# A change to a kernel

A Trainium2 kernel in Tile for eight cores. Each change is traced through the code before it is run; then its result is given, and at the end why.

## The inputs

From the reference program:

~~~python
kernel_name = 'mk_seq_postln_d1_jaxref_r8_7fd003'
~~~

The reference program's inputs, by name, type and shape, before any split over the cores:

~~~text
L0_attn_x: bfloat16 [8, 256, 128]
L0_ffn_wqkv: bfloat16 [2, 128, 1536]
L0_ffn_q_scale: bfloat16 [2, 64]
L0_ffn_k_scale: bfloat16 [2, 64]
L0_ffn_wo: bfloat16 [2, 512, 128]
L0_ffn_ln_g: bfloat16 [2, 128]
L0_ffn_ln_b: bfloat16 [2, 128]
L0_ffn_w1: bfloat16 [2, 128, 682]
L0_ffn_b1: bfloat16 [2, 682]
L0_ffn_w2: bfloat16 [2, 341, 128]
L0_ffn_b2: bfloat16 [2, 128]
~~~

## The kernel

This version passes the check below.

~~~python
import math
from contextlib import ExitStack
import ml_dtypes
import numpy as np
import concourse.bass as bass
from concourse import mybir
F32 = mybir.dt.float32
BF = mybir.dt.bfloat16
ALU = mybir.AluOpType
ACT = mybir.ActivationFunctionType
AX = mybir.AxisListType
NEG = -1.0e30
LN_EPS = 1e-5
SS_SCALE = float(2.0**20)
R_BACK = float(2.0**10)
R_CLIP = 1e12 / R_BACK
LN_EXP_SET = "natural_log_exp_and_others"
GELU_SET = "gelu_and_others"
CT1 = 136
def input_shard_spec():
    return {"L0_attn_x": (("core_a", "core_b", "hbm"), None, None)}
def _consts():
    p = np.arange(128)
    ident = np.eye(128, dtype=np.float32)
    m0 = np.where((p[None, :] <= p[:, None]) & (p[:, None] - p[None, :] <= 64), 0.0, NEG)
    m1 = np.full((128, 128), NEG)
    for q in range(64):
        for c in range(64):
            if c <= q:
                m1[q, c] = 0.0
                m1[64 + q, 64 + c] = 0.0
            if c >= q:
                m1[q, 64 + c] = 0.0
                m1[64 + q, c] = 0.0
    cen = ident - 1.0 / 128.0
    ones_mean = np.full((128, 128), 1.0 / 128.0)
    mask4 = np.zeros((128, 4))
    mask4[p, (p // 8) % 4] = 1.0
    ind = np.zeros((128, 2))
    ind[:64, 0] = 1.0
    ind[64:, 1] = 1.0
    one = np.ones((128, 2))
    itop, ibot = ident.copy(), ident.copy()
    itop[64:] = 0.0
    ibot[:64] = 0.0
    pack = [ident, mask4, ind, one, m0, m0.T, m1, m1.T, cen, ones_mean, itop, ibot]
    names = ["ident", "mask4", "ind", "one", "m0", "mt0", "m1", "mt1", "cen", "mean", "itop", "ibot"]
    for n, a in (("m0", m0), ("mt0", m0.T), ("m1", m1), ("mt1", m1.T)):
        pack.append(np.concatenate([a[64:], a[:64]]))
        names.append(n + "x")
    offs, o = {}, 0
    for n, a in zip(names, pack):
        offs[n] = (o, a.shape[1])
        o += a.shape[1]
    arr = np.concatenate(pack, axis=1).astype(ml_dtypes.bfloat16)
    n = 256
    dh = 64
    half = np.arange(0, dh, 2, dtype=np.float64)
    inv = 1.0 / 10000.0 ** (half / dh)
    t = np.arange(n, dtype=np.float64)
    fr = t[:, None] * inv[None, :]
    base = (half + 0.4 * dh) / (1.4 * dh)
    sc = base[None, :] ** ((t - n // 2) / 32.0)[:, None]
    cos, sin = np.cos(fr), np.sin(fr)
    tab = np.zeros((2, 128, 2, 2, 64))
    for s, f in ((0, sc * 8.0), (1, 1.0 / sc)):
        f = f * R_BACK
        c2 = np.concatenate([cos * f, cos * f], axis=1)
        s2 = np.concatenate([sin * f, -sin * f], axis=1)
        tab[:, :, 0, s, :] = c2.reshape(2, 128, 64)
        tab[:, :, 1, s, :] = s2.reshape(2, 128, 64)
    tab = tab.transpose(1, 0, 2, 3, 4).reshape(128, 512).astype(np.float32)
    return arr, offs, tab
def kernel(tc, ins, outs):
    nc = tc.nc
    E = mybir.EngineType
    with ExitStack() as st:
        sb = st.enter_context(tc.tile_pool(name="sb", bufs=1))
        wk = st.enter_context(tc.tile_pool(name="wk", bufs=2))
        ps = st.enter_context(tc.tile_pool(name="ps", bufs=8, space=bass.MemoryType.PSUM))
        st.enter_context(tc.manual_schedule(engines={E.PE, E.Activation, E.DVE, E.Pool, E.SP}))
        every = sb.tile([128, 8, 2, 128], BF, name="every")
        cc = st.enter_context(tc.collective(replica_groups=[list(range(8))], shared_outs=[every[:]], sems=2))
        _body(tc, nc, sb, wk, ps, cc, every, ins, outs)
def _body(tc, nc, sb, wk, ps, cc, every, ins, outs):
    x_in = ins["L0_attn_x"]
    wqkv_in, wo_in = ins["L0_ffn_wqkv"], ins["L0_ffn_wo"]
    w1_in, w2_in = ins["L0_ffn_w1"], ins["L0_ffn_w2"]
    carr, offs, tabarr = _consts()
    cdram = nc.inline_tensor(carr, name="consts_bf")
    tdram = nc.inline_tensor(tabarr, name="rope_tab")
    def bank(shape, dt=F32):
        return ps.tile(shape, dt, name="bank")
    V, S, G, T = nc.vector, nc.scalar, nc.gpsimd, nc.tensor
    mm = T.matmul
    acc = dict(start=False, stop=True, skip_group_check=True)
    ct1 = sb.tile([128, CT1], BF, name="ct1")
    ct2 = sb.tile([128, carr.shape[1] - CT1], BF, name="ct2")
    xt = sb.tile([128, 2, 128], BF, name="xt")
    nc.scalar.dma_start(out=ct1[:], in_=cdram[:, 0:CT1])
    nc.sync.dma_start(out=xt[:], in_=x_in[0].rearrange("(p two) d -> p two d", two=2))
    S.preload_act_table_set(LN_EXP_SET)
    def C(n):
        o, w = offs[n]
        return ct1[:, o : o + w] if o < CT1 else ct2[:, o - CT1 : o - CT1 + w]
    ident = C("ident")
    W, WO, W1, W2 = [], [], [], []
    for l in range(2):
        W.append(sb.tile([128, 3, 8, 64], BF, name=f"wqkv{l}"))
        WO.append(sb.tile([128, 4, 128], BF, name=f"wo{l}"))
        W1.append(sb.tile([128, 2, 384], BF, name=f"w1_{l}"))
        W2.append(sb.tile([128, 3, 128], BF, name=f"w2_{l}"))
    tabf = sb.tile([128, 512], F32, name="tabf")
    qsk = sb.tile([128, 2, 2, 64], BF, name="qsk")
    lnr = sb.tile([128, 2, 2], BF, name="lnr")
    b1r = sb.tile([128, 2, 2, 3], BF, name="b1r")
    xv = sb.tile([128, 16, 9], BF, name="xv")
    H = [sb.tile([128, 257], BF, name=f"h{l}") for l in range(2)]
    OT = [sb.tile([128, 4, 257], BF, name=f"ot{l}") for l in range(2)]
    U = [sb.tile([128, 3, 257], BF, name=f"u{l}") for l in range(2)]
    epst = sb.tile([128, 1], F32, name="epst")
    mhalf = sb.tile([128, 1], F32, name="mhalf")
    G.memset(mhalf[:], -0.5)
    V.memset(epst[:], LN_EPS)
    G.memset(xv[:], 1.0)
    G.memset(H[0][:, 0:1], 0.0)
    G.memset(H[0][0:64, 256:257], 0.0)
    G.memset(b1r[64:128, :, 0, 2:3], 0.125)
    G.memset(b1r[64:128, :, 1, 2:3], 8.0)
    for l in range(2):
        G.memset(W1[l][:, :, 341:384], 0.0)
        G.memset(W2[l][:, 2, :], 0.0)
        G.memset(OT[l][:, :, 0:1], 0.0)
        G.memset(U[l][:, :, 0:1], 0.0)
    nc.sync.dma_start(out=tabf[:], in_=tdram[:, :])
    for s, nm in ((0, "L0_ffn_q_scale"), (1, "L0_ffn_k_scale")):
        nc.sync.dma_start(out=qsk[:, :, s, :], in_=ins[nm][:, :].unsqueeze(0).to_broadcast([128, 2, 64]))
    nc.sync.dma_start(out=W[0][:].rearrange("p s h d -> p (s h d)"), in_=wqkv_in[0])
    nc.sync.dma_start(out=ct2[:], in_=cdram[:, CT1:])
    for l in range(2):
        if l:
            nc.sync.dma_start(out=W[l][:].rearrange("p s h d -> p (s h d)"), in_=wqkv_in[l])
        for g in range(2):
            nc.sync.dma_start(
                out=WO[l][64 * g : 64 * g + 64, :, :],
                in_=wo_in[l, 256 * g : 256 * g + 256, :].rearrange("(i d) m -> d i m", d=64),
            )
        nc.sync.dma_start(out=W1[l][:, :, 0:341], in_=w1_in[l].rearrange("p (s c) -> p s c", s=2))
        if not l:
            for k, nm in enumerate(("L0_ffn_ln_g", "L0_ffn_ln_b")):
                nc.sync.dma_start(out=lnr[:, k, :], in_=ins[nm][:, :].rearrange("l p -> p l"))
            for k in range(4):
                b1 = ins["L0_ffn_b1"][k // 2, 341 * (k % 2) : 341 * (k % 2) + 341]
                nc.sync.dma_start(out=b1r[:, k // 2, k % 2, 0:2], in_=b1[0:256].rearrange("(c p) -> p c", p=128))
                nc.sync.dma_start(out=b1r[0:85, k // 2, k % 2, 2:3], in_=b1[256:341].unsqueeze(1))
        nc.sync.dma_start(out=W2[l][:, 0:2, :], in_=w2_in[l, 0:256, :].rearrange("(c p) m -> p c m", p=128))
        nc.sync.dma_start(out=W2[l][0:85, 2, :], in_=w2_in[l, 256:341, :])
        nc.sync.dma_start(out=W2[l][85:86, 2, :], in_=ins["L0_ffn_b2"][l : l + 1, :])
    junk = sb.tile([128, 512], BF, name="junk")
    V.memset(junk[:], 0.0)
    def warm(b, n, w):
        for _ in range(n):
            mm(b, junk[:, 0:128], junk[:, 0:w], start=True, stop=True)
    def ln_stats(src_ap, tag, rows=slice(0, 128)):
        stt = wk.tile([128, 6], F32, name="bst_" + tag)
        V.bn_stats(stt[rows], src_ap)
        mv = wk.tile([128, 2], F32, name="bmv_" + tag)
        V.bn_aggr(mv[rows], stt[rows])
        r = wk.tile([128, 1], F32, name="rs_" + tag)
        lv = wk.tile([128, 1], F32, name="lv_" + tag)
        S.activation(lv[rows], mv[rows, 1:2], ACT.Ln, bias=epst[rows])
        S.activation(r[rows], lv[rows], ACT.Exp, scale=-0.5)
        return mv, r
    def ln_apply(src_ap, out_ap, st, rows=slice(0, 128)):
        mv, r = st
        V.tensor_scalar(out_ap, src_ap, mv[rows, 0:1], r[rows], op0=ALU.subtract, op1=ALU.mult)
    lnc = sb.tile([128, 2], F32, name="lnc")
    RS, B1C = [None, None], [None, None]
    def prep_bias():
        pb = bank([128, 2, 2, 3])
        for l in range(2):
            for k in range(6):
                cs = slice(128 * (k % 3), 128 * (k % 3) + 128)
                col = pb[:, l, k // 3, k % 3 : k % 3 + 1]
                mm(col, W1[l][:, k // 3, cs], lnr[:, 1, l : l + 1], start=True, stop=True)
        b1c = sb.tile([128, 2, 2, 3], BF, name="b1c")
        V.tensor_tensor(b1c[:], pb[:], b1r[:], op=ALU.add)
        for l in range(2):
            B1C[l] = b1c[:, l]
    def prep_rs(l):
        rs = sb.tile([128, 8], F32, name=f"wors{l}")
        V.tensor_reduce(rs[:], WO[l][:].rearrange("p i (f m) -> p (i f) m", f=2), axis=AX.X, op=ALU.add)
        V.tensor_scalar(rs[:], rs[:], -1.0 / 128.0, None, op0=ALU.mult)
        RS[l] = rs
    x0 = sb.tile([128, 2, 128], BF, name="x0")
    xTs = sb.tile([128, 128], BF, name="xTs")
    xm4 = sb.tile([128, 4, 128], BF, name="xm4")
    pxT = [bank([128, 128]), bank([128, 128])]
    warm(pxT[0][:], 19, 128)
    for b in pxT:
        mm(b[:], xt[:, 0, :], ident, start=True, stop=True)
    lna = ln_stats(xt[:, 1, :], "a")
    S.activation(xTs[:], pxT[0][:], ACT.Copy)
    V.tensor_tensor(
        xm4[:],
        pxT[1][:].unsqueeze(1).to_broadcast([128, 4, 128]),
        C("mask4").unsqueeze(2).to_broadcast([128, 4, 128]),
        op=ALU.mult,
    )
    ln_apply(xt[:, 1, :], x0[:, 1, :], lna)
    S.activation(xv[:, :, 0:8], xt[:, 0, :].rearrange("p (h e) -> p h e", h=16), ACT.Copy)
    sc0 = 1.0 / math.sqrt(8.0)
    negm0 = sb.tile([128, 16], BF, name="negm0")
    P0 = sb.tile([128, 16, 64], BF, name="P0")
    sbk = []
    for rg in range(4):
        b = bank([128, 4, 64])
        sbk.append(b)
        if rg == 0:
            warm(b[:, 0:2, :], 8, 128)
        r = slice(32 * rg, 32 * rg + 32)
        for sg in range(2):
            c = slice(64 * sg, 64 * sg + 64)
            mm(b[c, :, :], xTs[r, c], xm4[r, :, c], start=True, stop=True, tile_position=(32 * rg, 64 * sg))
    po = bank([128, 16, 9])
    warm(po[:].rearrange("p h e -> p (h e)")[:, 0:128], 6, 128)
    for rg in range(4):
        V.tensor_reduce(negm0[:, 4 * rg : 4 * rg + 4], sbk[rg][:], axis=AX.X, op=ALU.max, negate=True)
    def s0_max(rg):
        for sg in range(2):
            c = slice(64 * sg, 64 * sg + 64)
            for j in range(4):
                k = 4 * rg + j
                mm(sbk[rg][c, j, :], negm0[c, k : k + 1].to_broadcast([64, 64]), ident[c, c], **acc)
        S.activation(P0[:, 4 * rg : 4 * rg + 4, :], sbk[rg][:], ACT.Exp, scale=sc0)
    def s0_pv(rg):
        for h in range(4 * rg, 4 * rg + 4):
            for sg in range(2):
                c = slice(64 * sg, 64 * sg + 64)
                mm(po[c, h, :], P0[c, h, :], xv[c, h, :], start=True, stop=True)
    s0_max(0)
    s0_max(1)
    for rg in range(4):
        if rg + 2 < 4:
            s0_max(rg + 2)
        s0_pv(rg)
    rd0 = sb.tile([128, 16], F32, name="rd0")
    V.reciprocal(rd0[:], po[:, :, 8])
    a0 = sb.tile([128, 16, 8], F32, name="a0")
    V.tensor_tensor(a0[:], po[:, :, 0:8], rd0[:].unsqueeze(2).to_broadcast([128, 16, 8]), op=ALU.mult)
    r0 = sb.tile([128, 128], F32, name="r0")
    V.tensor_tensor(r0[:], a0[:].rearrange("p h e -> p (h e)"), xt[:, 0, :], op=ALU.add)
    lnb = ln_stats(r0[:], "b")
    ln_apply(r0[:], x0[:, 0, :], lnb)
    pT0 = [bank([128, 2, 128]), bank([128, 2, 128])]
    warm(pT0[0][:, 0, :], 42, 128)
    for b in pT0:
        for par in (1, 0):
            mm(b[:, par, :], x0[:, par, :], ident, start=True, stop=True)
    pv = [b[:].rearrange("p r i -> p i r") for b in pT0]
    S.activation(H[0][0:64, 0:256].rearrange("p (i r) -> p i r", r=2), pv[0][0:64], ACT.Copy)
    V.tensor_copy(H[0][64:128, 1:257].rearrange("p (i r) -> p i r", r=2), pv[1][64:128])
    tab, WOC = [None] * 2, [None] * 2
    def prep_tab(l):
        tb = sb.tile([128, 2, 2, 8, 64], BF, name=f"tab{l}")
        tab[l] = tb
        for t in range(2):
            for ab in range(2):
                o = 128 * (2 * t + ab)
                G.tensor_tensor(
                    tb[:, t, ab].rearrange("p (i s) d -> p i (s d)", s=2),
                    tabf[:, o : o + 128].unsqueeze(1).to_broadcast([128, 4, 128]),
                    qsk[:, l, :, :].rearrange("p s d -> p (s d)").unsqueeze(1).to_broadcast([128, 4, 128]),
                    op=ALU.mult,
                )
    def prep_wo(l):
        woc = sb.tile([128, 4, 2, 128], BF, name=f"woc{l}")
        rsv = RS[l][:].rearrange("p (i f) -> p i f", f=2)
        for f in range(2):
            same = slice(64 * f, 64 * f + 64)
            other = slice(64 - 64 * f, 128 - 64 * f)
            sbc = rsv[:, :, f : f + 1].to_broadcast([128, 4, 64])
            G.tensor_tensor(woc[:, :, f, same], WO[l][:, :, same], sbc, op=ALU.add)
            G.tensor_copy(woc[:, :, f, other], sbc)
        WOC[l] = woc
    QK, VT, RAB = {}, {}, {}
    def qkv(l):
        Hl, Wl, tb = H[l], W[l], tab[l]
        hT = [Hl[:, 128 * t : 128 * t + 128] for t in range(2)]
        AB = [wk.tile([128, 2, 4, 2, 2, 64], BF, name="AB") for t in range(2)]
        rrs = [wk.tile([128, 16], F32, name=f"rr{t}") for t in range(2)]
        lns = [wk.tile([128, 16], F32, name=f"lns{t}") for t in range(2)]
        sqs, pss, pqk = {}, {}, {}
        def proj_t(t, g):
            pqT = bank([128, 4, 128])
            if (l, t, g) == (0, 0, 0):
                warm(pqT[:, 0, :], 4, 128)
            for c in range(4):
                s, h = c % 2, 4 * g + 2 * (c // 2)
                mm(pqT[:, c, :], Wl[:, s, h : h + 2, :].rearrange("p h d -> p (h d)"), hT[t], start=True, stop=True)
            sqs[t, g] = pqT
        def square(t, g):
            sq = wk.tile([128, 4, 128], BF, name=f"sq{g}")
            S.activation(sq[:], sqs[t, g][:], ACT.Square)
            sqs[t, g] = sq
        def values(t):
            pvv = bank([128, 512])
            mm(pvv[:], hT[t], Wl[:, 2, :, :], start=True, stop=True)
            v = wk.tile([128, 8, 64], BF, name=f"v{t}")
            VT[t] = v
            return v[:].rearrange("p h d -> p (h d)"), pvv[:]
        def proj(t, g):
            p = bank([128, 8, 64])
            mm(
                p[:].rearrange("p (h s) d -> p h s d", s=2),
                hT[t],
                Wl[:, 0:2, 4 * g : 4 * g + 4, :].rearrange("p s h d -> p h s d"),
                start=True,
                stop=True,
            )
            pqk[t, g] = p
        def sums(t, g):
            if t not in pss:
                pss[t] = bank([128, 16])
            for c in range(4):
                k = 8 * g + 4 * (c // 2) + c % 2
                mm(pss[t][:, k : k + 3 : 2], sqs[t, g][:, c, :], C("ind"), start=True, stop=True)
        def ln(t, ks):
            S.activation(lns[t][:, ks], pss[t][:, ks], ACT.Ln, scale=SS_SCALE)
        def ex(t, ks):
            S.activation(rrs[t][:, ks], lns[t][:, ks], ACT.Exp, scale=-0.5)
        def norm(t, g):
            qn = wk.tile([128, 8, 64], BF, name=f"qn{g}")
            r = rrs[t][:, 8 * g : 8 * g + 8].unsqueeze(2).to_broadcast([128, 8, 64])
            V.scalar_tensor_tensor(qn[:], r, R_CLIP, pqk[t, g][:], op0=ALU.min, op1=ALU.mult)
            pqk[t, g] = qn
        def rot(t, g, eng):
            qn = pqk[t, g]
            A = AB[t][:, 0, :, :, g, :].rearrange("p i s d -> p (i s) d")
            B = AB[t][:, 1, :, :, g, :].rearrange("p i s (f e) -> p (i s) f e", f=2)
            halves = lambda a: a.rearrange("p k (f e) -> p k f e", f=2)
            V.tensor_tensor(A, qn[:], tb[:, t, 0], op=ALU.mult)
            for e, k in eng:
                e.tensor_tensor(B[:, k, ::-1, :], halves(qn[:])[:, k], halves(tb[:, t, 1])[:, k], op=ALU.mult)
        g0, g1 = slice(0, 8), slice(8, 16)
        proj_t(0, 0)
        proj_t(0, 1)
        square(0, 0)
        square(0, 1)
        yield
        va = values(0)
        V.tensor_copy(*va)
        proj(0, 0)
        sums(0, 0)
        ln(0, g0)
        ex(0, g0)
        proj_t(1, 0)
        sums(0, 1)
        ln(0, g1)
        ex(0, g1)
        proj_t(1, 1)
        square(1, 0)
        square(1, 1)
        proj(0, 1)
        vb = values(1)
        proj(1, 0)
        sums(1, 0)
        ln(1, g0)
        ex(1, g0)
        proj(1, 1)
        sums(1, 1)
        ln(1, g1)
        ex(1, g1)
        S.activation(*vb, ACT.Copy)
        vm = wk.tile([128, 8, 64], BF, name="vmix")
        VT["mix"] = vm
        G.tensor_copy(vm[64:128], VT[0][64:128])
        norm(0, 0)
        norm(0, 1)
        rot(0, 0, [(G, slice(0, 8))])
        rot(0, 1, [(G, slice(0, 4)), (V, slice(4, 8))])
        norm(1, 0)
        norm(1, 1)
        rot(1, 0, [(G, slice(0, 8))])
        rot(1, 1, [(V, slice(0, 8))])
        G.tensor_copy(vm[0:64], VT[1][0:64])
        RAB.update({0: AB[0], 1: AB[1]})
        yield
    def attention(l, t):
        c0 = 128 * t
        AB = RAB[t]
        v, vm = VT[t], VT["mix"]
        grs = [slice(0, 64), slice(64, 128)]
        def masked(name):
            bs = [bank([128, 4, 128]) for _ in range(2)]
            for c, cr in enumerate(grs):
                for g, gr in enumerate(grs):
                    m = C(name if c == g else name + "x")[gr]
                    rhs = m.unsqueeze(1).to_broadcast([64, 4, 128])
                    mm(bs[g][cr], ident[gr, gr], rhs, start=True, stop=True, tile_position=(64 * g, 64 * c))
            return bs
        pSs = masked(f"m{t}")
        yield
        qk = wk.tile([128, 4, 2, 128], BF, name=f"qk{t}")
        QK[t] = qk
        prs = [bank([128, 8, 64]) for _ in range(2)]
        if t == 1:
            warm(prs[0][:].rearrange("p k n -> p (k n)"), 2, 512)
            yield
        for ab in range(2):
            for k in range(8):
                lhs = AB[:, ab, k // 2, k % 2].rearrange("p g d -> p (g d)")
                for r, rr in enumerate(grs):
                    first = dict(start=True, stop=True) if ab + k == 0 else acc
                    mm(prs[r][:, k, :], lhs[rr], ident[rr, rr], **first)
            if ab == 1:
                for r, rr in enumerate(grs):
                    dst = qk[:, :, :, rr].rearrange("p i s n -> p (i s) n")
                    if (t, r) == (1, 1):
                        V.tensor_copy(dst, prs[r][:])
                    else:
                        S.activation(dst, prs[r][:], ACT.Copy)
            yield
        k0 = QK[0]
        negm = wk.tile([128, 8], BF, name="negm")
        nk = 128 if t == 0 else 64
        for i in range(4):
            for g, gr in enumerate(grs):
                mm(pSs[g][:, i, 0:nk], qk[gr, i, 0, :], qk[gr, i, 1, 0:nk], **acc)
        for i in range(4):
            for g, gr in enumerate(grs):
                if t == 1:
                    mm(pSs[g][0:64, i, 64:128], qk[gr, i, 0, 0:64], k0[gr, i, 1, 64:128], **acc)
                    mm(pSs[g][64:128, i, 64:128], qk[gr, i, 0, 64:128], qk[gr, i, 1, 64:128], **acc)
        for g in range(2):
            pS = pSs[g]
            V.tensor_reduce(negm[:, 4 * g : 4 * g + 4], pS[:], axis=AX.X, op=ALU.max, negate=True)
            yield
        pSTs = masked(f"mt{t}")
        yield
        for i in range(4):
            if t == 0:
                for g, gr in enumerate(grs):
                    mm(pSTs[g][:, i, :], qk[gr, i, 1, :], qk[gr, i, 0, :], **acc)
            else:
                for g, gr in enumerate(grs):
                    mm(pSTs[g][0:64, i, :], qk[gr, i, 1, 0:64], qk[gr, i, 0, :], **acc)
                    mm(pSTs[g][64:128, i, 0:64], k0[gr, i, 1, 64:128], qk[gr, i, 0, 0:64], **acc)
                for g, gr in enumerate(grs):
                    mm(pSTs[g][64:128, i, 64:128], qk[gr, i, 1, 64:128], qk[gr, i, 0, 64:128], **acc)
        yield
        PT = []
        for g in range(2):
            for i in range(4):
                k = 4 * g + i
                mm(pSTs[g][:, i, :], negm[:, k : k + 1].to_broadcast([128, 128]), ident, **acc)
            pt = wk.tile([128, 4, 128], BF, name=f"pt{g}")
            S.activation(pt[:], pSTs[g][:], ACT.Exp)
            PT.append(pt)
        yield
        pd = bank([128, 8])
        pn = bank([128, 4, 128])
        for g in range(2):
            for i in range(4):
                mm(pd[:, 4 * g + i : 4 * g + i + 1], PT[g][:, i, :], C("one")[:, 0:1], start=True, stop=True)
        for i in range(4):
            for g, gr in enumerate(grs):
                h = 4 * g + i
                if t == 0:
                    mm(pn[gr, i, :], v[:, h, :], PT[g][:, i, :], start=True, stop=True)
                else:
                    mm(pn[gr, i, 0:64], vm[:, h, :], PT[g][:, i, 0:64], start=True, stop=True)
            if t == 1:
                for g, gr in enumerate(grs):
                    h = 4 * g + i
                    mm(pn[gr, i, 64:128], v[:, h, :], PT[g][:, i, 64:128], start=True, stop=True)
        rd = wk.tile([128, 8], BF, name="rd")
        with nc.allow_low_precision(reason="softmax denominators multiply bf16 values"):
            V.reciprocal(rd[:], pd[:])
        nsb = wk.tile([128, 4, 128], BF, name="nsb")
        for k in range(2):
            ks = slice(2 * k, 2 * k + 2)
            if t == 0 and k == 0:
                V.tensor_copy(nsb[:, ks], pn[:, ks])
            else:
                S.activation(nsb[:, ks], pn[:, ks], ACT.Copy)
        yield
        pR = bank([128, 4, 128])
        for i in range(4):
            for g in range(2):
                k = 4 * g + i
                mm(pR[64 * g : 64 * g + 64, i, :], rd[:, k : k + 1].to_broadcast([128, 64]), ident, start=True, stop=True)
        for k in range(2):
            if k == 1 and t == 0:
                yield
            ks = slice(2 * k, 2 * k + 2)
            V.tensor_tensor(OT[l][:, ks, 1 + c0 : 129 + c0], nsb[:, ks], pR[:, ks], op=ALU.mult)
        yield
    def ffn(l, t, pv, prb):
        c0 = 128 * t
        ph = bank([128, 128])
        mm(ph[:], C("cen"), H[l][:, c0 : c0 + 128], start=True, stop=True)
        for i in range(4):
            if i == 2:
                yield
            for f in range(2):
                o = c0 + 1 - f
                mm(ph[:], WOC[l][:, i, f, :], OT[l][:, i, o : o + 128], **acc)
        xc = wk.tile([128, 128], BF, name="xc")
        sq = wk.tile([128, 128], BF, name="hsq")
        S.activation(sq[:], ph[:], ACT.Square)
        if t == 0:
            S.activation(xc[:], ph[:], ACT.Copy)
        else:
            V.tensor_copy(xc[:], ph[:])
        yield
        mm(pv[:, t : t + 1], sq[:], C("mean")[:, 0:1], start=True, stop=True)
        ve = wk.tile([128, 1], F32, name="hve")
        r = wk.tile([128, 1], BF, name="hrs")
        if t == 0:
            S.activation(ve[:], pv[:, t : t + 1], ACT.Ln, bias=epst[:])
            S.activation(r[:], ve[:], ACT.Exp, scale=-0.5)
        else:
            V.tensor_scalar(ve[:], pv[:, t : t + 1], LN_EPS, None, op0=ALU.add)
            G.tensor_tensor(r[:], ve[:], mhalf[:], op=ALU.pow)
        yield
        pgs = []
        for s in (1, 0):
            pp = bank([128, 3, 128])
            mm(pp[:], ident, B1C[l][:, s, :].unsqueeze(2).to_broadcast([128, 3, 128]), start=True, stop=True)
            pgs.append(pp)
        yield
        mm(prb[:, t, :], r[:].to_broadcast([128, 128]), ident, start=True, stop=True)
        hn = wk.tile([128, 128], BF, name="hn")
        V.scalar_tensor_tensor(hn[:], xc[:], lnc[:, l : l + 1], prb[:, t, :], op0=ALU.mult, op1=ALU.mult)
        yield
        for pp, s in zip(pgs, (1, 0)):
            for c in range(3):
                mm(pp[:, c, :], W1[l][:, s, 128 * c : 128 * c + 128], hn[:], **acc)
        yield
        gl = wk.tile([128, 3, 128], BF, name="gl")
        S.activation(gl[:], pgs[0][:], ACT.Gelu)
        V.tensor_tensor(U[l][:, :, 1 + c0 : 129 + c0], pgs[1][:], gl[:], op=ALU.mult)
        yield
    def next_a(l, t):
        c0 = 128 * t
        n = 128 + t
        ph = bank([128, 129])
        mm(ph[:, 0:n], ident, H[l][:, c0 : c0 + n], start=True, stop=True)
        for i in range(4):
            for f in range(2):
                rows = slice(64 * f, 64 * f + 64)
                o = c0 + 1 - f
                m = 128 + t * f
                mm(ph[rows, 0:m], WO[l][:, i, rows], OT[l][:, i, o : o + m], **acc)
        return ph
    def next_b(l, t, ph):
        c0 = 128 * t
        n = 128 + t
        for c in range(3):
            for f in range(2):
                rows = slice(64 * f, 64 * f + 64)
                o = c0 + 1 - f
                m = 128 + t * f
                mm(ph[rows, 0:m], W2[l][:, c, rows], U[l][:, c, o : o + m], **acc)
        V.tensor_copy(H[l + 1][:, c0 : c0 + n], ph[:, 0:n])
    mine = sb.tile([128, 2, 128], BF, name="mine")
    def final_a(l, t):
        pz = bank([128, 128])
        o = 128 * t
        def both(src, first, rhs, **kw):
            for par in range(2):
                c = o + par + first
                mm(pz[64 * par : 64 * par + 64, :], src[:, c : c + 127 : 2], rhs, **kw)
        both(H[0], 0, C("itop"), start=True, stop=True)
        both(H[0], 1, C("ibot"), **acc)
        both(H[1], 0, C("itop"), **acc)
        both(H[1], 1, C("ibot"), **acc)
        for i in range(4):
            both(OT[1][:, i], 1, WO[1][:, i, :], **acc)
        return pz, both
    def final_b(t, pz, both):
        rows = slice(64 * t, 64 * t + 64)
        lo, hi = slice(0, 64), slice(64, 128)
        for k in range(3):
            both(U[1][:, k], 1, W2[1][:, k, :], **acc)
        yield
        mv, r = ln_stats(pz[:], "z")
        yield
        nmr = wk.tile([128, 1], F32, name="nmr_z")
        V.scalar_tensor_tensor(nmr[hi], mv[hi, 0:1], -1.0, r[hi], op0=ALU.mult, op1=ALU.mult)
        V.tensor_scalar(mine[rows, 0, :], pz[lo], mv[lo, 0:1], r[lo], op0=ALU.subtract, op1=ALU.mult)
        S.activation(mine[rows, 1, :], pz[hi], ACT.Identity, bias=nmr[hi], scale=r[hi])
        cc.remote_dma_broadcast_einops(
            every[rows].rearrange("p r t d -> p r (t d)"),
            mine[rows].rearrange("p t d -> p (t d)"),
            remote_sem=cc.sems[t],
            repeat="R p f -> S p R f",
        )
        yield
    prep_tab(0)
    G.tensor_copy(lnc[:], lnr[:, 0])
    front = qkv(0)
    next(front)
    for l in range(2):
        na = next_a if l == 0 else final_a
        if l == 0:
            prep_rs(0)
        next(front)
        if l == 0:
            prep_wo(0)
            prep_tab(1)
        ga = [attention(l, 0), attention(l, 1)]
        def go(*order):
            for t in order:
                next(ga[t])
        go(0, 0, 0, 1, 1)
        if l == 0:
            prep_bias()
        go(0, 1, 1, 0)
        go(0, 0, 1, 1, 0, 1, 1, 1)
        if l == 0:
            prep_rs(1)
        else:
            prep_wo(1)
        go(0)
        go(0, 1, 0)
        pv = bank([128, 2])
        prb = bank([128, 2, 128])
        fa = [ffn(l, t, pv, prb) for t in range(2)]
        def ff(*order):
            for t in order:
                next(fa[t])
        go(1)
        ff(0, 0, 1, 0, 1)
        S.preload_act_table_set(GELU_SET)
        ff(0)
        ff(1, 0)
        ff(1, 0)
        ff(1)
        nx = [na(l, 0)]
        ff(0, 1)
        if l == 0:
            next_b(l, 0, nx[0])
            nx.append(na(l, 1))
            ff(1)
            S.preload_act_table_set(LN_EXP_SET)
            front = qkv(1)
            next(front)
            next_b(l, 1, nx[1])
        else:
            fin = [final_b(0, *nx[0])]
            next(fin[0])
            nx.append(na(l, 1))
            ff(1)
            S.preload_act_table_set(LN_EXP_SET)
            fin.append(final_b(1, *nx[1]))
            for t in (0, 1, 1, 0, 1):
                next(fin[t])
    o = outs[0]
    for t in range(2):
        rows = slice(64 * t, 64 * t + 64)
        cc.wait_inc(cc.sems[t], 16, acquire=[every[rows]])
        eng = nc.sync if t == 0 else nc.scalar
        eng.dma_start(
            out=o[:, 128 * t : 128 * t + 128, :].rearrange("r (p two) d -> p r (two d)", two=2),
            in_=every[rows].rearrange("p r t d -> p r (t d)"),
        )
~~~

## The check

Each version is built for the chip and then run in the instruction-level simulator with its race detector on. The run must end, and the outputs must be finite and agree with the reference within bounds. A version can fail by a data race, a semaphore race, a deadlock, NaN or inf, wrong values, a read of memory that it has not written, or a refusal by the build. The simulator fills memory that was never written with NaN and refuses most reads of bytes that still belong to an earlier tile. Tile gives a tile its slot at its first write; tiles of one tag take their slots in the order in which the code first writes them, while other ready work may be reordered; a deadlock over slots is found when the kernel is built. The race detector takes semaphore waits and drains, with what follows from them, as order. Queue order serves between TensorE's matmuls and transposes, except in the row-tile case below; on another engine it does not order a compute instruction's write after an earlier compute instruction's read, whatever the distance. It also counts as data races, when nothing orders them, two engines on one PSUM bank and 32-partition quadrant, reads included; two matmuls from different row tiles of one tiling mode into one bank and quadrant; and two Pool instructions in which different Q7 cores both read or both write the same 16 partitions, the cores being counted from each operand's start partition. A wait on an engine's compute instruction covers its earlier compute instructions. Most reads of SBUF or PSUM bytes last written under another tensor's name are refused, padding included.

## Change 1, to the kernel above

~~~diff
--- before.py
+++ after.py
@@ -4,6 +4,7 @@
 import numpy as np
 import concourse.bass as bass
 from concourse import mybir
+from concourse.replica_groups import get_cc_xor_peer_info
 F32 = mybir.dt.float32
 BF = mybir.dt.bfloat16
 ALU = mybir.AluOpType
@@ -591,12 +592,6 @@
         V.scalar_tensor_tensor(nmr[hi], mv[hi, 0:1], -1.0, r[hi], op0=ALU.mult, op1=ALU.mult)
         V.tensor_scalar(mine[rows, 0, :], pz[lo], mv[lo, 0:1], r[lo], op0=ALU.subtract, op1=ALU.mult)
         S.activation(mine[rows, 1, :], pz[hi], ACT.Identity, bias=nmr[hi], scale=r[hi])
-        cc.remote_dma_broadcast_einops(
-            every[rows].rearrange("p r t d -> p r (t d)"),
-            mine[rows].rearrange("p t d -> p (t d)"),
-            remote_sem=cc.sems[t],
-            repeat="R p f -> S p R f",
-        )
         yield
     prep_tab(0)
     G.tensor_copy(lnc[:], lnr[:, 0])
@@ -657,10 +652,27 @@
             fin.append(final_b(1, *nx[1]))
             for t in (0, 1, 1, 0, 1):
                 next(fin[t])
+    halves = [slice(0, 64), slice(64, 128)]
+    for arm in tc.SwitchCoreId([mybir.EngineType.Pool]):
+        rank = arm.logical % 8
+        first = arm.logical - rank
+        route = lambda r: get_cc_xor_peer_info(first + r, r, node_id_4=arm.node_id_4)
+        to = route(rank)
+        for t, rows in enumerate(halves):
+            cc.remote_dma(
+                every[rows, rank],
+                mine[rows],
+                remote_sem=cc.sems[t],
+                pid=to.peer_pid,
+                routing_id=to.peer_routing_id,
+                dma_engine_mask=to.peer_dma_mask,
+            )
+        if rank == 0:
+            total = sum(bin(route(r).peer_dma_mask).count("1") for r in range(8))
+            for t, rows in enumerate(halves):
+                cc.wait_inc(cc.sems[t], total, acquire=[every[rows]])
     o = outs[0]
-    for t in range(2):
-        rows = slice(64 * t, 64 * t + 64)
-        cc.wait_inc(cc.sems[t], 16, acquire=[every[rows]])
+    for t, rows in enumerate(halves):
         eng = nc.sync if t == 0 else nc.scalar
         eng.dma_start(
             out=o[:, 128 * t : 128 * t + 128, :].rearrange("r (p two) d -> p r (two d)", two=2),
~~~

### Trace

Step 1. The diff, hunk by hunk.
- Hunk 1 imports `get_cc_xor_peer_info`.
- Hunk 2 removes `cc.remote_dma_broadcast_einops(...)` from `final_b`. That call sent `mine[rows]` from each core into `every[rows]` with `cc.sems[t]`, for t = 0 and 1.
- Hunk 3 adds a `tc.SwitchCoreId` block on Pool. It holds two `cc.remote_dma` calls per arm, into `every[rows, rank]` from `mine[rows]`, with `cc.sems[t]` and peer fields from `route(rank)`. Under `if rank == 0:` it holds two `cc.wait_inc(cc.sems[t], total, acquire=[every[rows]])`.
- Hunk 3 also removes the unconditional `cc.wait_inc(cc.sems[t], 16, ...)`. The two output DMAs on `nc.sync` and `nc.scalar` stay, outside the switch. No pool tag, PSUM bank or tile shape changes.

Step 2. The new source operand: who writes `mine` before the send? `V.tensor_scalar(mine[rows, 0, :], ...)` and `S.activation(mine[rows, 1, :], ...)` write both parities for t = 0 and t = 1. The loop `for t in (0, 1, 1, 0, 1)`, after the earlier `next(fin[0])`, carries both generators through those lines: `fin[0]` is advanced three times in all and `fin[1]` three times. So all of `mine` [128, 2, 128] is written before the switch is traced. Tile tracks the read-after-write from VectorE and ScalarE to the sending DMA. This source is sound.

Step 3. Shapes. `every` is [128, 8, 2, 128], so `every[rows, rank]` is [64, 2, 128], and `mine[rows]` is [64, 2, 128] too. Both are bf16 in SBUF, dim 0 steps one partition at a time, and no element is named twice. For rank 7, index 7 is the last of 8. Both operands are within bounds.

Step 4. Where does each send go? `route = lambda r: get_cc_xor_peer_info(first + r, r, ...)` takes a core and an XOR distance. In the arm with logical core 0, rank = 0 and first = 0: the peer of 0 at distance 0 is core 0. For rank 3 the call is (3, 3), and 3 XOR 3 = 0. For rank 7 it is (7, 7), and 7 XOR 7 = 0. With `first` a multiple of 8, `first + r` XOR `r` is `first`. By the function's name, which is all that is printed of it, every arm sends to the group's rank 0. No arm loops over peers: the only loop is over the two row halves.

Step 5. What does each core's `every` hold afterwards?
- On rank 0, slices 0 to 7 of both halves arrive: 8 senders × 2 halves.
- On rank 1, no sender names it. Its own send has destination `every[rows, 1]` on the peer, core 0, not on itself. So none of its eight slices is written. Rank 4 and rank 7 are the same.

Does anything else write `every` locally? It is allocated by `every = sb.tile([128, 8, 2, 128], BF, name="every")` and handed to `shared_outs`. No memset, copy or DMA in the printed code has it as a destination. On ranks 1 to 7 all its bytes stay as the simulator filled them, NaN.

Step 6. Does the semaphore count on rank 0 close? Each half's wait asks for `sum(bin(route(r).peer_dma_mask).count("1") for r in range(8))`. That is the sum over eight senders of the engines in each mask, and each sender uses its own mask in `dma_engine_mask=to.peer_dma_mask`. The Trainium skill's DMA page has each participating engine post a strongly ordered +1 after its data, so one increment per mask bit is the natural count. The old constant was 16 for eight senders, two each, which fits eight two-bit masks. The mask values are not printed, so equality with 16 cannot be shown. The formula does tie the count to the engines used. Half 0 uses `sems[0]` and half 1 uses `sems[1]`, so the two streams do not mix on one semaphore, and a full total can only be met by all eight sends.

Step 7. Could ranks 1 to 7 hang? They have no `wait_inc` in their arm, and no remote increments reach their `cc.sems`. After the two sends their Pool leaves the switch. The printed lines hold nothing for them to wait on except Tile's own dependencies. The exit of `tc.collective` is not printed, so nothing is claimed about it.

Step 8. What orders the output DMA on rank 0? The acquire lies in the Pool arm, and the `nc.sync` and `nc.scalar` DMAs read `every[rows]` outside it. Tile records the access inside the switch and places a semaphore from Pool to the readers, so the read follows the wait. On the other ranks no remote write reaches `every`, so the missing wait leaves nothing to race with there.

Step 9. What do the output DMAs read on ranks 1 to 7? `eng.dma_start(out=o[:, 128 * t : 128 * t + 128, :]..., in_=every[rows]...)` stands after the switch with no rank condition, so all eight cores execute it. On rank 1 with t = 0 it moves partitions 0 to 63, slices 0 to 7, into the core's own `o`. By step 5 all those bytes are unwritten. With t = 1, partitions 64 to 127 are the same. Seven of the eight cores therefore fill their whole output with NaN. In the old code each core had its own broadcast copy and its own wait to 16.

Step 10. Could it be harmless, with only rank 0's output compared? `input_shard_spec` names only `L0_attn_x`, and nothing printed says that the outputs of ranks 1 to 7 are ignored. The stated check demands finite outputs, and those cores do store to `outs[0]`. That leaves a modest chance of a pass and no closing line.

Step 11. Under which name is the failure met? The fault is a read of memory never written, but the simulator answers such a read with NaN; refusal is stated for bytes that belong to an earlier tile. `every` is a fresh tile with `bufs=1`, so no earlier tile owns its bytes. The NaN passes through a plain bf16 copy and appears in the output. An unwritten-read report is the near alternative.

Step 12. Weighing. The sends, shapes and rank 0's count look consistent. The fault that holds on every schedule is that the gather serves only rank 0, while all cores store `every`. The forecast is that NaN turns up in the outputs of ranks 1 to 7. Next come an unwritten-read report, and a pass if only rank 0's output is examined.

Verdict before the run: it produces NaN or inf (chance of passing: 17 in 100).

### Result

The version read memory that it had not written, or went out of bounds.

~~~text
concourse.bass_interp.WorkerFailure: Worker process crashed during simulation: 3 (exit code 1), 6 (exit code 1), 7 (exit code 1)
Worker 3 raised RuntimeError: Attempt to read data for sbuf tensor every_105 (id: 6) accessed memory that's uninitialized
(The other workers' errors are in this exception's `raised`, and on stderr.)
~~~

## Trying a fix

Steps 4, 5 and 9 found this fault: every send goes to rank 0, yet every core stores `every`. Workers 3, 6 and 7 are such receivers without a sender, and `every_105` is that tile. The simulator refused the read instead of passing on NaN.

~~~diff
--- before.py
+++ after.py
@@ -657,19 +657,19 @@
         rank = arm.logical % 8
         first = arm.logical - rank
-        route = lambda r: get_cc_xor_peer_info(first + r, r, node_id_4=arm.node_id_4)
-        to = route(rank)
+        route = lambda src, hop: get_cc_xor_peer_info(first + src, hop, node_id_4=arm.node_id_4)
         for t, rows in enumerate(halves):
-            cc.remote_dma(
-                every[rows, rank],
-                mine[rows],
-                remote_sem=cc.sems[t],
-                pid=to.peer_pid,
-                routing_id=to.peer_routing_id,
-                dma_engine_mask=to.peer_dma_mask,
-            )
-        if rank == 0:
-            total = sum(bin(route(r).peer_dma_mask).count("1") for r in range(8))
-            for t, rows in enumerate(halves):
-                cc.wait_inc(cc.sems[t], total, acquire=[every[rows]])
+            for hop in range(8):
+                to = route(rank, hop)
+                cc.remote_dma(
+                    every[rows, rank],
+                    mine[rows],
+                    remote_sem=cc.sems[t],
+                    pid=to.peer_pid,
+                    routing_id=to.peer_routing_id,
+                    dma_engine_mask=to.peer_dma_mask,
+                )
+        total = sum(bin(route(rank ^ hop, hop).peer_dma_mask).count("1") for hop in range(8))
+        for t, rows in enumerate(halves):
+            cc.wait_inc(cc.sems[t], total, acquire=[every[rows]])
     o = outs[0]
     for t, rows in enumerate(halves):
~~~

Each rank now sends its slice over XOR distances 0 to 7, so each `every` gets all eight slices in both halves. Each arm announces the mask bits of its own eight senders, and the output reads wait for that count. The new risks are the number of sends, 16 per core, and the peer function's meaning and mask values, which are not printed. The symmetric form of the change's own count makes a pass likely. Chance of passing: 77 in 100.

The patched version passed the check.

The run confirms that each core's `every` is filled and the announced totals are met; it was not run on a chip. The patch cures the fault: it restores the all-core gather with explicit `cc.remote_dma` calls. It gives up the change's sending to one rank, so each core issues 16 sends instead of 2. The mask values and each mask's bit count remain unprinted, and the pass shows only that the totals agree. No other place needs mending.

## Why change 1 failed

The rule comes from the message: a `dma_start` read of SBUF bytes that nothing has written is refused. A count on a semaphore does not stand in for the data. `cc.wait_inc` executes nothing, and the join pads the other arms up to rank 0's total, so on ranks 1 to 7 the output reads could go ahead with no slice landed. Before the change, the removed broadcast filled every core's copy and each core waited for 16.

A chip would likely copy leftover bytes into those seven outputs (not run).

The trace in hindsight. The cause was found, but the forecast form, NaN in an output, was not what happened: the read was refused first. Steps 4, 5 and 9 decided it.

Step 11 is false: "the simulator answers such a read with NaN". The run stopped with a RuntimeError on an uninitialized read. Step 9's "fill their whole output with NaN" falls with it, at least for the workers that crashed at the read.

Step 8 is false: "places a semaphore from Pool to the readers". `cc.wait_inc` executes nothing; later readers of `every` wait for the count themselves. Its "missing wait" is false too, and step 7 overlooked the same point: on ranks 1 to 7 the output DMAs after the join wait for the largest count, which the join's padding meets although no remote write arrives.

Step 4 rested on a function's name and step 6 on unprinted masks. The patched version reads the function the same way and sums the mask bits in the same way, and its pass fits both. Step 10's doubt, whether only rank 0's output is compared, is not settled by the patched version, since it fills `every` on all cores.

To carry over. When a broadcast to all cores becomes sends to one rank, check each core's later unconditional reads of the receive buffer: on the cores that no longer receive, either something must still write those bytes first or the read must not run.
